# A change to a kernel

A Trainium2 kernel in raw Bass. Each change is traced through the code before it is run; then its result is given, and at the end why.

## The inputs

From the reference program:

~~~python
kernel_name = 'mk_adaln_d1_jaxref_r8_3e5533'
~~~

The reference program's inputs, by name, type and shape:

~~~text
L0_attn_x: float32 [2, 1024, 128]
L0_attn_Wq: float32 [256, 128]
L0_attn_Wk: float32 [256, 128]
L0_attn_Wv: float32 [1024, 128]
L0_attn_Wk_enc: float32 [256, 128]
L0_attn_Wv_enc: float32 [1024, 128]
L0_attn_Wout: float32 [128, 1024]
L0_ffn_W1: float32 [8, 128, 512]
L0_ffn_b1: float32 [8, 512]
L0_ffn_W2: float32 [8, 512, 128]
L0_ffn_b2: float32 [8, 128]
L0_ffn_Wr: float32 [128, 8]
L0_ffn_br: float32 [8]
L0_c: float32 [2, 128]
L0_wmod: float32 [128, 768]
~~~

## The kernel

This version passes the check below. Parts that the changes do not touch are left out, as marked.

~~~python
from contextlib import ExitStack
import concourse.bass as bass
from concourse import mybir
F32 = mybir.dt.float32
F16 = mybir.dt.float16
BF16 = mybir.dt.bfloat16
ACT = mybir.ActivationFunctionType
ALU = mybir.AluOpType
AX = mybir.AxisListType
P = 128
B, N, D = 2, 1024, 128
H, FD, HD = 16, 16, 64
ENC = 64
E, PF = 8, 512
PT = PF // P
TILES = B * N // P
BT = N // P
PAIRS = H // 2
NP = B * PAIRS
# ... lines 20 to 26 stand in the diff
SQ_BIAS = 2.0 ** -0.5
A_BUFS = 4
S_BUFS = 2
LAG = 3
def _units():
    first = lambda s: [(0, 512, s, 0, 0), (512, 384, s, 1, 128), (896, 128, s, 3, 384)]
    full = lambda s, j: [(0, 512, s, j, 512), (512, 512, s, j + 1, 512)]
    last = lambda s: [(0, 512, s, 4, 512), (512, 384, s, 5, 640), (896, 128, s, 7, 896)]
    mid = [(0, 256, 0, 2, 256), (256, 256, 0, 6, 768), (512, 256, 1, 2, 256), (768, 256, 1, 6, 768)]
    enc = [(0, 512, None, "enc", 0), (512, 512, None, "enc", 512)]
    return [enc, first(0), first(1), mid, full(0, 0), full(0, 2), last(0), full(1, 0), full(1, 2), last(1)]
UNITS = _units()
NU = len(UNITS)
# ... lines 40 to 42 left out
def adaln_block(nc, x, wqkT, wvT, woT, w1, b1T, w2, b2, wr, br, cT, wmod, ident, half_count, before, out):
    ctx = ExitStack()
    with ctx:
        def sb(name, shape, dt):
            return ctx.enter_context(nc.sbuf_tensor(name, shape, dt))
        def sem(name):
            return ctx.enter_context(nc.semaphore(name))
        xs = sb("xs", [P, TILES, D], F32)
        hTf = sb("hTf", [P, TILES * P], F32)
        hh = sb("hh", [P, TILES * P], F16)
        hl = sb("hl", [P, TILES * P], F16)
        ch = sb("ch", [P, TILES * P], F16)
        cl = sb("cl", [P, TILES * P], F16)
        WA = 3 * 256 + 3 * 1024
        wah = sb("wah", [P, WA], F16)
        wal = sb("wal", [P, WA], F16)
        Q0, K0, KE0, V0, VE0, O0 = 0, 256, 512, 768, 768 + 1024, 768 + 2048
# ... lines 60 to 63 left out
        C = sb("C", [P, NP, BT, 2, HD + 1], F32)
        vst = sb("vst", [P, 2, PAIRS, 2 * VW], F16)
        id32 = sb("id32", [P, P], F32)
        arena = sb("arena", [P, 49152 // 4], F32)
        def view(byte, shape, dt):
            n = 1
            for s in shape:
                n *= s
            size = n * (4 if dt == F32 else 2)
            a = arena[:, byte // 4:(byte + size) // 4]
            if dt != F32:
                a = a.bitcast(dt)
            if len(shape) > 1:
                names = "abcd"[:len(shape)]
                a = a.rearrange(f"p ({' '.join(names)}) -> p {' '.join(names)}",
                                **{n_: s for n_, s in zip(names, shape)})
            return a
        xn = view(0, [TILES, D], F32)
        wst = view(8192, [WA], F32)
        wms = view(8192 + WA * 4, [6 * D], F32)
        cums = view(8192 + WA * 4 + 6 * D * 4, [N], F32)
        ffs = view(32768, [E * PF], F32)
# ... lines 86 to 95 stand in the diff
        tmp = [view(16384 + 512 * i, [D], F32) for i in range(2)]
        xn2 = view(24576, [TILES, D], F32)
        G = [view(8192 * i, [PT, 512], F32) for i in range(2)]
        Glo = [view(16384 + 4096 * i, [PT, 512], F16) for i in range(2)]
        acc = view(32768, [TILES, D], F32)
# ... lines 101 to 107 stand in the diff
        scT = sb("scT", [P, B], F32)
        scb = view(30720, [B, P], F32)
        modT = sb("modT", [P, 4, B], F32)
        gate = sb("gate", [P, 4, P], F32)
# ... lines 112 to 123 stand in the diff
        mx = sb("mx", [P, TILES], F32)
        wts = view(40960, [TILES, 32], F32)
        wT = view(43008, [4, P], F32)
        ps = ctx.enter_context(nc.psum_tensor("ps", [P, 8, 512], F32))
        Sb = [ps[:, 2 * i:2 * i + 2, :].rearrange("p a b -> p (a b)") for i in range(2)]
        sQ = nc.dram_tensor("scratch_q", [B, P, PAIRS, N], F16, kind="Internal").ap()
# ... lines 130 to 142 stand in the diff
        hh_done = sem("hh_done"); hl_done = sem("hl_done")
        scan_done = sem("scan_done"); chi_done = sem("cum_hi"); clo_done = sem("cum_lo")
        prj_ps = sem("projection_products"); prj_hi = sem("projection_hi"); prj_out = sem("projection_out")
        prj_free = sem("projection_bank_free")
        v_stored = [sem("v_stored_even"), sem("v_stored_odd")]; stacked = [sem("stacked_batch0"), sem("stacked_batch1")]
        enc_ps = sem("enc_products"); enc_hi = sem("enc_hi"); enc_lo = sem("enc_lo")
        slot = [sem("slot0_loaded"), sem("slot1_loaded")]
        s_ready = sem("scores_ready");
        sq_done = sem("squared"); mk_done = sem("masked"); lo_done = sem("a_lo_done")
        av_done = sem("a_buffers_free_and_units_done")
        y_free = sem("y_bank_free")
        z_done = sem("z_done"); an_done = sem("normalized"); at_ps = sem("attn_transposed")
        at_hi = sem("attnT_hi"); at_lo = sem("attnT_lo"); o_ps = sem("out_products"); g_done = sem("gated")
        x1_done = sem("x1_done")
        sc_ps = sem("router_products"); rt = sem("router_step"); exp_done = sem("exp_done")
        w_ready = sem("expert_weights_ready"); wt_ps = sem("weights_transposed"); wt_done = sem("wT_done")
        up_ps = sem("up_products"); g_ok = sem("gelu_done"); glo = sem("gelu_lo"); up_free = sem("g_buffer_free")
        dn_ps = sem("down_products"); acc_done = sem("accumulated"); b2_ps = sem("b2_products")
        fin_done = sem("final_done"); out_done = sem("out_stored"); fstep = sem("final_step")
        prj_c = sem("running_sums_out"); count_done = sem("half_counts_in_C"); chain = sem("vector_chain"); z0 = sem("den_ready"); dn_free = sem("down_bank_free")
        TOTAL_PRJ = 5 * 4
        def part_at(name, c, g):
            return plain[name][:, bass.ds(c // 2, 1), g, bass.ds((c % 2) * 512, 512)].rearrange("p a t -> p (a t)")
        def sums_at(c, i, half):
            at = C[:, bass.ds((c // 2) * PAIRS + 4 * half, 4), bass.ds((c % 2) * CT + i, 1), :, 0:HD]
            return at.rearrange("p n a s e -> p (n a) s e")
        block = ctx.enter_context(nc.Block())
        @block.sync
        def _(sp):
            sp.dma_start(cs[:], cT).then_inc(ld_c, 16)
# ... lines 173 to 179 stand in the diff
            sp.dma_start(wst[:, O0:WA], woT).then_inc(ld_wa, 16)
            sp.dma_start(ffs, w1).then_inc(ld_w1, 16)
            for dst, src in ((hc[:], half_count), (wrs[:], wr), (b1s[:], b1T)):
                sp.dma_start(dst, src).then_inc(ld_k, 16)
            sp.dma_start(brs[:], br.partition_broadcast(P)).then_inc(ld_k, 16)
            sp.wait_ge(ff_split, 2)
            sp.dma_start(ffs, w2).then_inc(ld_w2, 16)
            def store_v(c):
                for i in range(CT):
                    sp.wait_ge(prj_out, 12 * c + 4 + 2 * (i + 1))
# ... lines 190 to 202 stand in the diff
                    for s in range(2):
# ... lines 204 to 230 stand in the diff
            sp.dma_start(bef, before).then_inc(ld_b2, 16)
            for q in range(4):
                sp.dma_start(b2s[32 * q:32 * q + E, :], b2).then_inc(ld_b2, 16)
            with sp.Fori(0, NP // 2 - 1) as it:
                for hf in range(2):
                    sp.wait_ge(av_done, it * (2 * NU) + (NU * (hf + 1) + A_BUFS))
                    load(it * 2 + (hf + 2), hf)
            with sp.Fori(0, CH) as c:
                sp.wait_ge(fin_done, c + 1)
                sp.dma_start(out[bass.ds(c * CT, CT)].rearrange("t p d -> p t d"), acc[:, bass.ds(c * CT, CT), :]).then_inc(out_done, 16)
            sp.wait_ge(out_done, 16 * CH)
        @block.gpsimd
        def _(gp):
            for hf in range(2):
                gp.memset(vst[:, hf].rearrange("p a (s v) -> p a s v", s=2)[:, :, :, HD:HD + 1], 1.0)
                gp.memset(vencst[:, hf, :, HD:HD + 1], 1.0)
                gp.memset(vencst[:, hf, :, VW - 1:VW], 0.0)
                gp.memset(vst[:, hf].rearrange("p a (s v) -> p a s v", s=2)[:, :, :, VW - 1:VW], 0.0)
            gp.memset(sqb[:], SQ_BIAS).then_inc(setup_done, 1)
            for n, (ready, hi, lo) in enumerate(((ld_w1, w1h[:].rearrange("p e f -> p (e f)"), w1l[:].rearrange("p e f -> p (e f)")),
                                                 (ld_w2, w2h[:].rearrange("p e a d -> p (e a d)"), w2l[:].rearrange("p e a d -> p (e a d)")))):
                gp.wait_ge(ready, 16)
                gp.tensor_scalar(hi, ffs, 1.0, 0.0, ALU.mult, ALU.add).then_inc(ff_split, 1)
                gp.wait_ge(ff_split, 2 * n + 1)
# ... lines 255 to 260 stand in the diff
            def squared(it, k):
                gp.wait_ge(sq_done, it * (2 * NU) + (k + 1))
                gp.sem_inc(pool_turn, 1)
            with gp.Fori(0, NP // 2) as it:
                for k in range(2 * NU):
                    a = A32[k % A_BUFS]
                    kk = k % NU
                    if kk == 0:
                        squared(it, k)
                        gp.tensor_scalar(a, a, 1.0, 0.5, ALU.mult, ALU.add).then_inc(mk_done, 1)
                    elif kk == 3:
                        squared(it, k)
                        tri(a.rearrange("p (b c) -> p b c", b=4)[:, :, 0:P], 4).then_inc(mk_done, 1)
                    elif kk in MASKED:
# ... lines 275 to 286 stand in the diff
        @block.scalar
        def _(act):
            act.wait_ge(ld_c, 32)
            nc.scalar.activation(scT[:], cs[:], ACT.Silu).then_inc(silu_done, 1)
            def stddev(k):
                act.wait_ge(var_done, k)
                nc.scalar.activation(rs[:, 1, :], rs[:, 0, :], ACT.Sqrt).then_inc(std_done, 1)
            def hidden_hi(k):
                with act.Fori(0, CH) as c:
                    act.wait_ge(hTf_done, CH * k + c + 1)
                    nc.scalar.activation(hh[:, bass.ds(c * 512, 512)], hTf[:, bass.ds(c * 512, 512)], ACT.Copy).then_inc(hh_done, 1)
            stddev(1)
            act.wait_ge(ld_wa, 48)
            nc.scalar.activation(wah[:], wst, ACT.Copy).then_inc(wa_hi, 1)
            hidden_hi(0)
# ... lines 302 to 307 stand in the diff
            act.sem_inc(prj_c, 8)
            with act.Fori(0, CH) as c:
                for u in range(TOTAL_PRJ):
                    act.wait_ge(prj_ps, c * TOTAL_PRJ + (u + 1))
                    bank = ps[:, u % 4, :]
                    if u < 4:
                        dst = part_at(("qh", "kh")[u // 2], c, u % 2)
                        nc.scalar.activation(dst, bank, ACT.Copy).then_inc(prj_hi, 1)
                    elif u < 12:
                        i, half = (u - 4) // 2, u % 2
                        if half == 0:
                            act.wait_ge(v_stored[i % 2], c * 32 + 16 * (i // 2 + 1))
                        dst = vst[:, i % 2, 4 * half:4 * half + 4].rearrange("p a (s v) -> p a s v", s=2)[:, :, :, 0:HD]
                        nc.scalar.activation(dst, bank.rearrange("p (a s e) -> p a s e", a=4, s=2), ACT.Copy).then_inc(prj_hi, 1)
                    else:
# ... lines 323 to 338 stand in the diff
                    act.wait_ge(s_ready, it * (2 * NU) + (k + 1))
                    act.wait_ge(av_done, it * (2 * NU) + (k + 1))
                    nc.scalar.activation(A32[k % A_BUFS], Sb[k % S_BUFS], ACT.Square, bias=sqb[:, 0:1],
                                         scale=SQ_SCALE).then_inc(sq_done, 1)
            with act.Fori(0, BT) as t:
                for b in range(B):
                    act.wait_ge(at_ps, t * 2 + (b + 1) + 2)
                    act.wait_ge(o_ps, t * 2 + (b + 1))
                    nc.scalar.activation(aTh[b].rearrange("p a t -> p (a t)"), Sb[b], ACT.Copy).then_inc(at_hi, 1)
# ... lines 348 to 353 left out
            act.sem_inc(g_ok, PT)
            with act.Fori(0, CH) as c:
                for e in range(E):
                    act.wait_ge(dn_ps, c * E + (e + 1))
                    for pt in range(PT):
                        act.wait_ge(up_ps, c * (E * PT) + (e * PT + pt + 1))
                        nc.scalar.activation(G[e % 2][:, pt, :], ps[:, pt, :], ACT.Gelu_apprx_tanh,
                                             bias=b1s[:, e, pt:pt + 1]).then_inc(g_ok, 1)
        @block.vector
        def _(v):
            step = [0]
            def link(ins):
                step[0] += 1
                ins.then_inc(chain, 1)
                v.wait_ge(chain, step[0])
            v.wait_ge(silu_done, 1)
# ... lines 370 to 378 stand in the diff
                v.wait_ge(agg_done, TILES * (k + 1))
                nc.vector.tensor_scalar(rs[:, 0, :], mv[:, :, 1], LN_EPS, None, ALU.add).then_inc(var_done, 1)
                v.wait_ge(var_done, k + 1)
                v.wait_ge(std_done, k + 1)
                link(nc.vector.reciprocal(rs[:, 2, :], rs[:, 1, :]))
                link(nc.vector.tensor_tensor(rs[:, 3, :], rs[:, 2, :], rs[:, 2, :], ALU.mult))
                link(nc.vector.tensor_tensor(rs[:, 3, :], rs[:, 3, :], rs[:, 0, :], ALU.mult))
                link(nc.vector.tensor_scalar(rs[:, 3, :], rs[:, 3, :], -0.5, 1.5, ALU.mult, ALU.add))
                link(nc.vector.tensor_tensor(rs[:, 2, :], rs[:, 2, :], rs[:, 3, :], ALU.mult))
            def normalise(k, dst):
                for t in range(TILES):
                    last = nc.vector.tensor_scalar(dst[:, t, :], xs[:, t, :], mv[:, t, 0:1], rs[:, 2, t:t + 1],
                                                   ALU.subtract, ALU.mult)
                    if t % CT == CT - 1:
                        last.then_inc(xn_done, 1)
            def modulate(k):
                for c in range(CH):
                    v.wait_ge(tr_done, CH * k + c + 1)
                    b = c // 2
                    nc.vector.tensor_scalar(hTf[:, 512 * c:512 * c + 512], ps[:, 4 + c % 2, :],
                                            modT[:, 2 * k + 1, b:b + 1], modT[:, 2 * k, b:b + 1],
                                            ALU.mult, ALU.add).then_inc(hTf_done, 1)
            def hidden_lo(k):
                with v.Fori(0, CH) as c:
                    v.wait_ge(hh_done, CH * k + c + 1)
                    nc.vector.tensor_tensor(hl[:, bass.ds(c * 512, 512)], hTf[:, bass.ds(c * 512, 512)],
                                            hh[:, bass.ds(c * 512, 512)], ALU.subtract).then_inc(hl_done, 1)
# ... lines 406 to 412 left out
            link(nc.vector.scalar_tensor_tensor(out=gate[:], in0=gtmp, scalar=-1.0, in1=gate[:],
                                                op0=ALU.add, op1=ALU.mult))
            link(nc.vector.tensor_scalar(gate[:], gate[:], 0.25, None, ALU.max))
            link(nc.vector.scalar_tensor_tensor(out=gate[:], in0=gtmp, scalar=-1.0, in1=gate[:],
                                                op0=ALU.add, op1=ALU.mult))
# ... lines 418 to 421 left out
            nc.vector.tensor_tensor(wal[:], wst, wah[:], ALU.subtract).then_inc(wa_lo, 1)
            hidden_lo(0)
            for b in range(B):
                v.wait_ge(hTf_done, 2 * b + 2)
                if b > 0:
                    v.wait_ge(clo_done, b)
                nc.vector.tensor_tensor_scan(cums, hTf[:, N * b:N * b + N], hTf[:, N * b:N * b + N], 0.0,
                                             ALU.add, ALU.bypass).then_inc(scan_done, 1)
# ... lines 430 to 435 stand in the diff
            last.then_inc(count_done, 1)
            v.wait_ge(setup_done, 1)
            with v.Fori(0, CH) as c:
                for u in range(12):
                    bank = ps[:, u % 4, :]
                    if u < 4:
                        v.wait_ge(prj_hi, c * 12 + (u + 1))
                        hi = part_at(("qh", "kh")[u // 2], c, u % 2)
                        lo = part_at(("ql", "kl")[u // 2], c, u % 2)
                        nc.vector.tensor_tensor(lo, bank, hi, ALU.subtract).then_inc(prj_out, 1)
                    elif u < 12:
                        i, half = (u - 4) // 2, u % 2
                        v.wait_ge(prj_hi, c * 12 + (u + 1))
# ... lines 449 to 467 stand in the diff
                    v.wait_ge(mk_done, it * (2 * (len(MASKED) + 1)) + n)
                else:
                    v.wait_ge(sq_done, it * (2 * NU) + (k + 1))
                a = A32[k % A_BUFS]
                hi = a.bitcast(BF16).rearrange("p (n two) -> p n two", two=2)[:, :, 1]
                nc.vector.tensor_tensor(Alo[k % A_BUFS], a, hi, ALU.subtract).then_inc(lo_done, 1)
            def evacuate(it, k):
                hf = k // NU
                v.wait_ge(av_done, it * (2 * NU) + (k + 1 + A_BUFS))
                for s, half in DONE_AFTER[k % NU]:
                    acc_c = C[:, bass.ds(it * 2 + hf, 1), 4 * half:4 * half + 4, s, :].rearrange("p a t e -> p (a t) e")
                    y = ps[:, 4 + 2 * s + half, 0:4 * (HD + 1)].rearrange("p (t e) -> p t e", t=4)
                    nc.vector.tensor_tensor(acc_c, y, acc_c, ALU.add).then_inc(y_free, 1)
            v.sem_inc(y_free, 4)
            with v.Fori(0, NP // 2) as it:
                for k in range(2 * NU):
                    low(it, k)
                    if k >= 2 and (k - 2) % NU in DONE_AFTER:
                        evacuate(it, k - 2)
# ... lines 487 to 501 stand in the diff
                                            ALU.subtract).then_inc(at_lo, 1)
                for b in range(B):
                    xt = xs[:, bass.ds(t + BT * b, 1), :].rearrange("p a d -> p (a d)")
                    v.wait_ge(o_ps, t * 2 + (b + 1) + 2)
# ... lines 506 to 512 stand in the diff
            hidden_lo(1)
            v.wait_ge(ld_b2, 16 * 5)
            v.wait_ge(sc_ps, 1)
            sc = sco
            link(nc.vector.tensor_tensor(sc, ps[:, 6, 0:TILES * E].rearrange("p (t e) -> p t e", e=E),
                                         brs[:, None, :].to_broadcast([P, TILES, E]), ALU.add))
            gt = cmp2[:, 0:TILES]
            eq = cmp2[:, TILES:2 * TILES]
            other = sc[:, :, None, :].to_broadcast([P, TILES, E, E])
            own = sc[:, :, :, None].to_broadcast([P, TILES, E, E])
            nc.vector.tensor_tensor(gt, other, own, ALU.is_gt)
            link(nc.vector.tensor_tensor(eq, other, own, ALU.is_equal))
            for t in range(TILES):
                last = nc.vector.tensor_tensor(eq[:, t], eq[:, t], bef, ALU.mult)
            link(last)
            link(nc.vector.tensor_tensor(gt, gt, eq, ALU.add))
# ... lines 529 to 532 left out
            nc.vector.tensor_tensor(rk, sc, mx[:, :, None].to_broadcast([P, TILES, E]), ALU.subtract).then_inc(rt, 1)
# ... lines 534 to 538 left out
            nc.vector.tensor_tensor(wts[:, :, 0:E], rk, mx[:, :, None].to_broadcast([P, TILES, E]), ALU.mult).then_inc(w_ready, 1)
            v.wait_ge(wt_ps, 1)
            nc.vector.tensor_copy(wT.rearrange("p a t -> p (a t)"), ps[:, 6, :]).then_inc(wt_done, 1)
            v.wait_ge(b2_ps, 1)
            nc.vector.tensor_copy(acc.rearrange("p (q i) d -> p i q d", i=4),
                                  ps[:, 0:4, :].rearrange("p i (q d) -> p i q d", d=D)).then_inc(acc_done, 1)
            v.wait_ge(acc_done, 1)
            v.sem_inc(dn_free, 2)
            with v.Fori(0, CH) as c:
                def accumulate(e):
                    v.wait_ge(dn_ps, c * E + (e + 1) + 2)
                    v.wait_ge(dn_free, c * E + (e + 2))
                    for i in range(CT):
                        at = acc[:, bass.ds(c * CT + i, 1), :].rearrange("p a d -> p (a d)")
# ... lines 553 to 557 left out
                for e in range(E):
                    for j in range(2):
                        v.wait_ge(g_ok, c * (E * PT) + (e * PT + 2 * j + 2 + PT))
                        g = G[e % 2][:, 2 * j:2 * j + 2, :]
                        hi = g.bitcast(BF16).rearrange("p a (n two) -> p a n two", two=2)[:, :, :, 1]
                        nc.vector.tensor_tensor(Glo[e % 2][:, 2 * j:2 * j + 2, :], g, hi, ALU.subtract).then_inc(glo, 1)
# ... lines 564 to 567 left out
                at = acc[:, bass.ds(c * CT, CT), :]
                row = gate[:, bass.ds(c // 2 + 2, 1), :].to_broadcast([P, CT, D])
                nc.vector.tensor_tensor(at, at, row, ALU.mult).then_inc(fstep, 1)
                v.wait_ge(fstep, c + 1)
                nc.vector.tensor_tensor(at, at, xs[:, bass.ds(c * CT, CT), :], ALU.add).then_inc(fin_done, 1)
        @block.tensor
        def _(pe):
            mm = nc.tensor.matmul
            def three(dst, sh, sl, mh, ml):
                mm(dst, sh, mh, start=True, stop=False)
                mm(dst, sh, ml, start=False, stop=False)
                return mm(dst, sl, mh, start=False, stop=True)
            def transposes(k, src):
                for c in range(CH):
                    pe.wait_ge(xn_done, CH * k + c + 1)
                    if c >= 2:
                        pe.wait_ge(hTf_done, CH * k + c - 1)
                    for i in range(CT):
                        last = nc.tensor.transpose(ps[:, 4 + c % 2, i * P:(i + 1) * P], src[:, CT * c + i, :], id32[:])
                    last.then_inc(tr_done, 1)
            pe.wait_ge(ld_c, 32)
            pe.wait_ge(silu_done, 1)
            for m, col in enumerate((0, 1, 3, 4)):
                mm(ps[:, 6, 2 * m:2 * m + 2], wms[:, col * D:(col + 1) * D], scT[:], start=True, stop=True)
            pe.wait_ge(scb_done, 1)
            for m, col in enumerate((2, 5)):
                for b in range(B):
                    last = mm(ps[:, 7, (2 * m + b) * D:(2 * m + b + 1) * D], scb[:, b, :], wms[:, col * D:(col + 1) * D],
                              start=True, stop=True)
            last.then_inc(mod_ps, 1)
            pe.wait_ge(ld_k, 16 * 5)
            transposes(0, xn)
# ... lines 600 to 605 stand in the diff
                        pe.wait_ge(prj_c, c * 8 + (u + 5))
                    elif u < 16:
                        pe.wait_ge(prj_out, c * 12 + (u - 3))
                    else:
                        pe.wait_ge(prj_c, c * 8 + (u - 15 + 8))
                    bank = ps[:, u % 4, :]
                    if u < 4:
                        w = Q0 + P * u
                        last = three(bank, wah[:, w:w + P], wal[:, w:w + P],
                                     hh[:, bass.ds(c * 512, 512)], hl[:, bass.ds(c * 512, 512)])
                    else:
                        i, w = ((u - 4) % 8) // 2, V0 + 512 * (u % 2)
                        xh, xl = (hh, hl) if u < 12 else (ch, cl)
# ... lines 619 to 661 stand in the diff
                pe.wait_ge(lo_done, it * (2 * NU) + (k + 1))
                if kk == 0:
                    for n, (s, half) in enumerate(GROUPS[:3]):
                        pe.wait_ge(y_free, it * 8 + (4 * hf + n + 1))
                        products(hf, k, [(512 * half + P * m, s, "enc", 4 * half + m) for m in range(4)], True)
                    return
                blocks = [(off + P * m, s, j, q0 // P + m) for off, w, s, j, q0 in UNITS[kk] for m in range(w // P)]
                last = products(hf, k, blocks, False)
                if kk == 1:
                    s, half = GROUPS[3]
                    pe.wait_ge(y_free, it * 8 + (4 * hf + 4))
                    last = products(hf, k - 1, [(512 * half + P * m, s, "enc", 4 * half + m) for m in range(4)], True)
                last.then_inc(av_done, 2 if kk == 1 else 1)
            pe.sem_inc(av_done, A_BUFS)
            for k in range(LAG):
                scores(0, k)
            with pe.Fori(0, NP // 2 - 1) as it:
                for k in range(2 * NU):
                    scores(it, k + LAG)
                    weighted(it, k)
            for k in range(2 * NU):
                if k + LAG < 2 * NU:
                    scores(NP // 2 - 1, k + LAG)
                weighted(NP // 2 - 1, k)
            pe.sem_inc(at_ps, 2)
# ... lines 687 to 693 stand in the diff
                                                   an[b][:, 2 * p:2 * p + 2, :].rearrange("p s e -> p (s e)"), id32[:])
                    last.then_inc(at_ps, 1)
                for b in range(B):
                    pe.wait_ge(at_lo, t * 2 + (b + 1) + 2)
                    pe.wait_ge(g_done, t * 2 + (b + 1))
                    bank = ps[:, 4 + b, 0:D]
                    for p in range(PAIRS):
                        w = slice(O0 + D * p, O0 + D * (p + 1))
                        mm(bank, aTh[b][:, p, :], wah[:, w], start=p == 0, stop=False)
                        mm(bank, aTh[b][:, p, :], wal[:, w], start=False, stop=False)
                        last = mm(bank, aTl[b][:, p, :], wah[:, w], start=False, stop=p == PAIRS - 1)
                    last.then_inc(o_ps, 1)
            transposes(1, xn2)
            pe.wait_ge(hTf_done, 2 * CH)
            for t in range(TILES):
# ... lines 709 to 719 left out
            pe.wait_ge(hl_done, 2 * CH)
            pe.wait_ge(ff_split, 4)
            pe.sem_inc(dn_ps, 2)
            with pe.Fori(0, CH) as c:
                def up(e):
                    for pt in range(PT):
                        pe.wait_ge(g_ok, c * (E * PT) + (e * PT + pt + 1))
                        w = slice(P * pt, P * (pt + 1))
                        three(ps[:, pt, :], w1h[:, e, w], w1l[:, e, w], hh[:, bass.ds(c * 512, 512)],
                              hl[:, bass.ds(c * 512, 512)]).then_inc(up_ps, 1)
                def down(e):
                    pe.wait_ge(dn_free, c * E + (e + 1))
                    pe.wait_ge(glo, c * (2 * E) + (2 * e + 2))
                    hi = G[e % 2].bitcast(BF16).rearrange("p a (n two) -> p a n two", two=2)[:, :, :, 1]
# ... lines 734 to 782 left out
~~~

## The check

Each version is built for the chip and then run in the instruction-level simulator with its race detector on. The run must end, and the outputs must be finite and agree with the reference within bounds. A version can fail by a data race, a semaphore race, a deadlock, NaN or inf, wrong values, a read of memory that it has not written, or a refusal by the build. The simulator fills memory that was never written with NaN and refuses most reads of bytes that still belong to an earlier tile.

## Change 1, to the kernel above

~~~diff
--- before.py
+++ after.py
@@ -20,7 +20,7 @@
 CH = 4
 CT = TILES // CH
 VW = 130
-VROW = (2 * BT + 1) * VW
+VROW = 2 * (BT + 1) * VW
 EPS = 1e-12
 LN_EPS = 1e-5
 SQ_SCALE = 0.25 * 2.0 ** -0.5
@@ -86,10 +86,11 @@
         plain = {n_: view(8192 * i, [B, 2, N], F16) for i, n_ in enumerate(("qh", "ql", "kh", "kl"))}
         A32 = [view(4096 * i, [1024], F32) for i in range(A_BUFS)]
         Alo = [view(16384 + 2048 * i, [1024], F16) for i in range(A_BUFS)]
-        SLOT = 9088
-        qS = [view(24576 + SLOT * i, [N], F16) for i in range(2)]
-        kS = [view(24576 + SLOT * i + 2048, [N + P], F16) for i in range(2)]
-        vS = [view(24576 + SLOT * i + 4352, [VROW], F16) for i in range(2)]
+        SLOT = 2 * (N + 2 * N + P + VROW)
+        SLOT0 = 49152 - 1024 - 2 * SLOT
+        qS = [view(SLOT0 + SLOT * i, [N], F16) for i in range(2)]
+        kS = [view(SLOT0 + SLOT * i + 2 * N, [2 * N + P], F16) for i in range(2)]
+        vS = [view(SLOT0 + SLOT * i + 2 * (3 * N + P), [VROW], F16) for i in range(2)]
         an = [view(4096 * i, [H, HD], F32) for i in range(2)]
         aTh = [view(8192 + 2048 * i, [PAIRS, P], F16) for i in range(2)]
         aTl = [view(12288 + 2048 * i, [PAIRS, P], F16) for i in range(2)]
@@ -101,7 +102,7 @@
         kenc_sb = hTf[:, 0:N].bitcast(F16).rearrange("p (b c s g t) -> p b c s g t", b=B, c=2, s=2, g=2)
         kenc = [[[kenc_sb[:, b, part, s] for s in range(2)] for part in range(2)] for b in range(B)]
         vencst = sb("vencst", [P, B, PAIRS, VW], F16)
-        stats = view(30720 + 1024, [TILES, 6], F32)
+        stats = view(20480, [TILES, 6], F32)
         mv = sb("mv", [P, TILES, 2], F32)
         rs = sb("rs", [P, 4, TILES], F32)
         cs = sb("cs", [P, B], F32)
@@ -112,12 +113,12 @@
         gtmp = view(8192 + WA * 4 + 6 * D * 4, [4, P], F32)
         hc = sb("hc", [P, BT], F32)
         sqb = sb("sqb", [P, 1], F32)
-        zr = sb("zr", [P, 2, H], F32)
+        zr = view(18432, [NP, BT, 2], F32)
         wrs = sb("wrs", [P, E], F32)
         brs = sb("brs", [P, E], F32)
-        bef = view(45568, [E, E], F32)
+        bef = view(48640, [E, E], F32)
         b1s = sb("b1s", [P, E, PT], F32)
-        b2s = view(45056, [D], F32)
+        b2s = view(48128, [D], F32)
         sco = view(0, [TILES, E], F32)
         rk = view(512, [TILES, E], F32)
         cmp2 = arena[:, 4096:4096 + 2048].rearrange("p (a b c) -> p a b c", a=2 * TILES, b=E)
@@ -130,13 +131,13 @@
         sK = nc.dram_tensor("scratch_k", [B, P, PAIRS, N], F16, kind="Internal").ap()
         sKE = nc.dram_tensor("scratch_k_enc", [B, P, PAIRS, P], F16, kind="Internal").ap()
         sV = nc.dram_tensor("scratch_v", [NP, P, VROW], F16, kind="Internal").ap()
-        ld_c = sem("c_loaded"); ld_x = sem("x_loaded"); ld_wa = sem("attn_weights_loaded")
+        ld_c = sem("c_loaded"); ld_x = [sem(f"x_loaded{q}") for q in range(CH)]; ld_wa = sem("attn_weights_loaded")
         ld_w1 = sem("w1_loaded"); ld_w2 = sem("w2_loaded"); ld_k = sem("consts_loaded"); ld_b2 = sem("b2_loaded")
         silu_done = sem("silu_done"); scb_done = sem("silu_broadcast")
         mod_ps = sem("mod_products"); mod_done = sem("mod_evacuated")
         gate_step = sem("gate_step"); gate_done = sem("gate_done")
         wa_hi = sem("wa_hi"); wa_lo = sem("wa_lo"); ff_split = sem("ffn_split")
-        setup_done = sem("setup_done"); kenc_zero = sem("kenc_zeroed"); pool_turn = sem("pool_turn")
+        setup_done = sem("setup_done"); kenc_zero = sem("kenc_zeroed"); pool_turn = sem("pool_turn"); enc_stored = sem("encoder_stored"); slot_zeroed = sem("slots_zeroed")
         st_done = sem("bn_stats_done"); agg_done = sem("bn_aggr_done")
         var_done = sem("var_plus_eps"); std_done = sem("std_done"); rstd_step = sem("rstd_step")
         xn_done = sem("xn_done"); tr_done = sem("transposed"); hTf_done = sem("hTf_done")
@@ -173,7 +174,7 @@
             sp.dma_start(wms, wmod).then_inc(ld_c, 16)
             for q in range(4):
                 sp.dma_start(xs[:, CT * q:CT * q + CT, :],
-                             x[CT * q:CT * q + CT].rearrange("t p d -> p t d")).then_inc(ld_x, 16)
+                             x[CT * q:CT * q + CT].rearrange("t p d -> p t d")).then_inc(ld_x[q], 16)
             sp.dma_start(id32[:], ident).then_inc(ld_k, 16)
             sp.dma_start(wst[:, 0:V0], wqkT).then_inc(ld_wa, 16)
             sp.dma_start(wst[:, V0:O0], wvT).then_inc(ld_wa, 16)
@@ -190,13 +191,6 @@
                     b, t = c // 2, CT * (c % 2) + i
                     sp.dma_start(sV[PAIRS * b:PAIRS * (b + 1), :, 2 * VW * t:2 * VW * (t + 1)].rearrange("n p v -> p n v"),
                                  vst[:, i % 2]).then_inc(v_stored[i % 2], 16)
-            def store_stack(b):
-                for name, dst, rows in (("qh", sQ, (0, 2)), ("ql", sQ, (1, 3)), ("kh", sK, (0, 1)), ("kl", sK, (2, 3))):
-                    for s in range(2):
-                        for r in rows:
-                            to = dst[b, 64 * s + 16 * r:64 * s + 16 * r + 16].rearrange("i (k g) t -> k i (g t)", g=2)
-                            sp.dma_start(to, plain[name][64 * s:64 * s + 64, b].rearrange("p g t -> p (g t)"))\
-                              .then_inc(stacked[b], 16)
             def store_encoder(b):
                 sp.wait_ge(enc_lo, 2 * b + 1)
                 for part, rows in ((0, (0, 1)), (1, (2, 3))):
@@ -204,27 +198,33 @@
                         for r in rows:
                             to = sKE[b, 64 * s + 16 * r:64 * s + 16 * r + 16].rearrange("i (k g) t -> k i (g t)", g=2)
                             sp.dma_start(to, kenc[b][part][s][64 * s:64 * s + 64].rearrange("p g t -> p (g t)"))\
-                              .then_inc(stacked[b], 16)
+                              .then_inc(enc_stored, 16)
                 sp.wait_ge(enc_lo, 2 * b + 2)
-                sp.dma_start(sV[PAIRS * b:PAIRS * (b + 1), :, 2 * VW * BT:VROW].rearrange("n p v -> p n v"), vencst[:, b]).then_inc(stacked[b], 16)
+                for s in range(2):
+                    rows, col = slice(64 * s, 64 * s + 64), VW * (2 * BT + s)
+                    sp.dma_start(sV[PAIRS * b:PAIRS * (b + 1), rows, col:col + VW].rearrange("n p v -> p n v"),
+                                 vencst[rows, b]).then_inc(enc_stored, 16)
             sp.sem_inc(v_stored[0], 16)
             sp.sem_inc(v_stored[1], 16)
+            store_encoder(0)
+            store_encoder(1)
             for c in range(CH):
                 store_v(c)
-                if c % 2:
-                    store_stack(c // 2)
-            store_encoder(0)
-            store_encoder(1)
             def load(n, hf):
-                for dst, src in ((qS[hf], sQ), (kS[hf][:, 0:N], sK), (kS[hf][:, N:N + P], sKE)):
-                    at = src[bass.ds(n // PAIRS, 1), :, bass.ds(n % PAIRS, 1), :]
+                lo, hi, V2 = slice(0, 64), slice(64, P), 2 * VW * BT
+                for dst, src, rows in ((qS[hf], sQ, slice(0, P)), (kS[hf][lo, 0:N], sK, lo), (kS[hf][hi, N:2 * N], sK, hi),
+                                       (kS[hf][:, 2 * N:], sKE, slice(0, P))):
+                    at = src[bass.ds(n // PAIRS, 1), rows, bass.ds(n % PAIRS, 1), :]
                     sp.dma_start(dst, at.rearrange("a p n t -> (a p) (n t)")).then_inc(slot[hf], 16)
-                sp.dma_start(vS[hf], sV[bass.ds(n, 1)].rearrange("a p t -> (a p) t")).then_inc(slot[hf], 16)
-            STACK = 16 * (16 + 8 + 1)
+                for rows, c0, c1 in ((slice(0, P), 0, V2), (lo, V2, V2 + VW), (hi, V2 + VW, V2 + 2 * VW)):
+                    sp.dma_start(vS[hf][rows, c0:c1], sV[bass.ds(n, 1), rows, c0:c1].rearrange("a p t -> (a p) t"))\
+                      .then_inc(slot[hf], 16)
+            sp.wait_ge(enc_stored, 16 * B * (8 + 2))
+            sp.wait_ge(slot_zeroed, 1)
             for hf in range(2):
                 sp.wait_ge(v_stored[hf], 16 * (TILES // 2 + 1))
             for b in range(B):
-                sp.wait_ge(stacked[b], STACK)
+                sp.wait_ge(stacked[b], 16 * 16)
             sp.wait_ge(ff_split, 4)
             load(0, 0)
             load(1, 1)
@@ -255,6 +255,24 @@
                 gp.tensor_tensor(lo, ffs, hi, ALU.subtract).then_inc(ff_split, 1)
             gp.wait_ge(clo_done, B)
             gp.memset(hTf[:, 0:N], 0.0).then_inc(kenc_zero, 1)
+            def store_stack(b):
+                for name, dst, rows in (("qh", sQ, (0, 2)), ("ql", sQ, (1, 3)), ("kh", sK, (0, 1)), ("kl", sK, (2, 3))):
+                    for s in range(2):
+                        for r in rows:
+                            to = dst[b, 64 * s + 16 * r:64 * s + 16 * r + 16].rearrange("i (k g) t -> k i (g t)", g=2)
+                            gp.dma_start(to, plain[name][64 * s:64 * s + 64, b].rearrange("p g t -> p (g t)"))\
+                              .then_inc(stacked[b], 16)
+            for b in range(B):
+                gp.wait_ge(prj_out, 12 * (2 * b + 1) + 4)
+                store_stack(b)
+            for b in range(B):
+                gp.wait_ge(stacked[b], 16 * 16)
+            for hf in range(2):
+                gp.memset(kS[hf][64:P, 0:N], 0.0)
+                gp.memset(kS[hf][0:64, N:2 * N], 0.0)
+                gp.memset(vS[hf][64:P, 2 * VW * BT:2 * VW * BT + VW], 0.0)
+                last = gp.memset(vS[hf][0:64, 2 * VW * BT + VW:VROW], 0.0)
+            last.then_inc(slot_zeroed, 1)
             def tri(ap, blocks):
                 return nc.gpsimd.affine_select(out=ap, in_=ap, compare_op=ALU.is_ge, fill=0.0, base=0,
                                                pattern=[[0, blocks], [1, P]], channel_multiplier=-1)
@@ -275,12 +293,12 @@
                         squared(it, k)
                         tri(a.rearrange("p (b c) -> p b c", b=2)[:, :, 0:P], 2)
                         tri(a[:, 896:1024].rearrange("p (b c) -> p b c", b=1), 1).then_inc(mk_done, 1)
-            gp.sem_inc(an_done, 2)
+            gp.wait_ge(z_done, 1)
             with gp.Fori(0, BT) as t:
                 for b in range(B):
-                    gp.wait_ge(z_done, t * 2 + (b + 1))
                     src = C[:, PAIRS * b:PAIRS * (b + 1), bass.ds(t, 1), :, 0:HD].rearrange("p n a s e -> p (n a) s e")
-                    zz = zr[:, b, :].rearrange("p (n s) -> p n s", s=2)[:, :, :, None].to_broadcast([P, PAIRS, 2, HD])
+                    zz = zr[:, PAIRS * b:PAIRS * (b + 1), bass.ds(t, 1), :].rearrange("p n a s -> p (n a) s")[:, :, :, None]\
+                        .to_broadcast([P, PAIRS, 2, HD])
                     gp.wait_ge(at_ps, t * 2 + (b + 1))
                     gp.sem_inc(pool_turn, 1)
                     gp.tensor_tensor(an[b].rearrange("p (n s) e -> p n s e", s=2), src, zz, ALU.mult).then_inc(an_done, 1)
@@ -302,6 +320,16 @@
             for b in range(B):
                 act.wait_ge(scan_done, b + 1)
                 nc.scalar.activation(ch[:, N * b:N * b + N], cums, ACT.Copy, scale=0.5).then_inc(chi_done, 1)
+            act.wait_ge(kenc_zero, 1)
+            for b in range(B):
+                act.wait_ge(enc_ps, 2 * b + 1)
+                for s in range(2):
+                    nc.scalar.activation(kenc_sb[:, b, 0, s, :, 64 * s:64 * s + 64],
+                                         ps[:, 4, 0:128].rearrange("p (g t) -> p g t", g=2), ACT.Copy).then_inc(enc_hi, 1)
+                act.wait_ge(enc_ps, 2 * b + 2)
+                for s in range(2):
+                    nc.scalar.activation(vencst[64 * s:64 * s + 64, b, :, 0:HD],
+                                         ps[64 * s:64 * s + 64, 5, :].rearrange("p (a e) -> p a e", e=HD), ACT.Copy).then_inc(enc_hi, 1)
             act.wait_ge(setup_done, 1)
             act.wait_ge(clo_done, B)
             act.wait_ge(count_done, 1)
@@ -323,16 +351,6 @@
                         i, half = (u - 12) // 2, u % 2
                         nc.scalar.activation(sums_at(c, i, half), bank.rearrange("p (a s e) -> p a s e", a=4, s=2),
                                              ACT.Copy).then_inc(prj_c, 1)
-            act.wait_ge(kenc_zero, 1)
-            for b in range(B):
-                act.wait_ge(enc_ps, 2 * b + 1)
-                for s in range(2):
-                    nc.scalar.activation(kenc_sb[:, b, 0, s, :, 64 * s:64 * s + 64],
-                                         ps[:, 4, 0:128].rearrange("p (g t) -> p g t", g=2), ACT.Copy).then_inc(enc_hi, 1)
-                act.wait_ge(enc_ps, 2 * b + 2)
-                for s in range(2):
-                    nc.scalar.activation(vencst[64 * s:64 * s + 64, b, :, 0:HD],
-                                         ps[64 * s:64 * s + 64, 5, :].rearrange("p (a e) -> p a e", e=HD), ACT.Copy).then_inc(enc_hi, 1)
             nc.scalar.preload_act_table(ACT.Square)
             with act.Fori(0, NP // 2) as it:
                 for k in range(2 * NU):
@@ -370,9 +388,10 @@
             nc.vector.tensor_copy(scb, scT[:, :, None].to_broadcast([P, B, P])).then_inc(scb_done, 1)
             def statistics(k):
                 if k == 0:
-                    v.wait_ge(ld_x, 16 * CH)
-                for t in range(TILES):
-                    nc.vector.bn_stats(stats[:, t, :], xs[:, t, :]).then_inc(st_done, 1)
+                    for t in range(TILES):
+                        if t % CT == 0:
+                            v.wait_ge(ld_x[t // CT], 16)
+                        nc.vector.bn_stats(stats[:, t, :], xs[:, t, :]).then_inc(st_done, 1)
                 for t in range(TILES):
                     v.wait_ge(st_done, TILES * k + t + 1)
                     nc.vector.bn_aggr(mv[:, t, :], stats[:, t, :]).then_inc(agg_done, 1)
@@ -430,6 +449,19 @@
                 v.wait_ge(chi_done, b + 1)
                 nc.vector.scalar_tensor_tensor(out=cl[:, N * b:N * b + N], in0=cums, scalar=0.5,
                                                in1=ch[:, N * b:N * b + N], op0=ALU.mult, op1=ALU.subtract).then_inc(clo_done, 1)
+            for b in range(B):
+                v.wait_ge(enc_hi, 4 * b + 2)
+                for s in range(2):
+                    last = nc.vector.tensor_tensor(kenc_sb[:, b, 1, s, :, 64 * s:64 * s + 64],
+                                                   ps[:, 4, 0:128].rearrange("p (g t) -> p g t", g=2),
+                                                   kenc_sb[:, b, 0, s, :, 64 * s:64 * s + 64], ALU.subtract)
+                last.then_inc(enc_lo, 1)
+                v.wait_ge(enc_hi, 4 * b + 4)
+                for s in range(2):
+                    last = nc.vector.tensor_tensor(vencst[64 * s:64 * s + 64, b, :, HD + 1:2 * HD + 1],
+                                                   ps[64 * s:64 * s + 64, 5, :].rearrange("p (a e) -> p a e", e=HD),
+                                                   vencst[64 * s:64 * s + 64, b, :, 0:HD], ALU.subtract)
+                last.then_inc(enc_lo, 1)
             v.wait_ge(ld_k, 16 * 5)
             for n in range(NP):
                 last = nc.vector.tensor_copy(C[:, n, :, :, HD], hc[:, :, None].to_broadcast([P, BT, 2]))
@@ -449,19 +481,6 @@
                         pair = vst[:, i % 2, 4 * half:4 * half + 4].rearrange("p a (s v) -> p a s v", s=2)
                         nc.vector.tensor_tensor(pair[:, :, :, HD + 1:2 * HD + 1], bank.rearrange("p (a s e) -> p a s e", a=4, s=2),
                                                 pair[:, :, :, 0:HD], ALU.subtract).then_inc(prj_out, 1)
-            for b in range(B):
-                v.wait_ge(enc_hi, 4 * b + 2)
-                for s in range(2):
-                    last = nc.vector.tensor_tensor(kenc_sb[:, b, 1, s, :, 64 * s:64 * s + 64],
-                                                   ps[:, 4, 0:128].rearrange("p (g t) -> p g t", g=2),
-                                                   kenc_sb[:, b, 0, s, :, 64 * s:64 * s + 64], ALU.subtract)
-                last.then_inc(enc_lo, 1)
-                v.wait_ge(enc_hi, 4 * b + 4)
-                for s in range(2):
-                    last = nc.vector.tensor_tensor(vencst[64 * s:64 * s + 64, b, :, HD + 1:2 * HD + 1],
-                                                   ps[64 * s:64 * s + 64, 5, :].rearrange("p (a e) -> p a e", e=HD),
-                                                   vencst[64 * s:64 * s + 64, b, :, 0:HD], ALU.subtract)
-                last.then_inc(enc_lo, 1)
             def low(it, k):
                 if k % NU in MASKED or k % NU == 0:
                     n = sum(1 for j in range(k + 1) if j % NU in MASKED or j % NU == 0)
@@ -487,15 +506,11 @@
                 evacuate(it, 2 * NU - 1)
             v.sem_inc(at_lo, 2)
             v.sem_inc(g_done, 2)
+            v.wait_ge(y_free, 4 * NP + 4)
+            nc.vector.tensor_scalar(zr[:], C[:, :, :, :, HD], EPS, None, ALU.add).then_inc(z0, 1)
+            v.wait_ge(z0, 1)
+            nc.vector.reciprocal(zr[:], zr[:]).then_inc(z_done, 1)
             with v.Fori(0, BT) as t:
-                for b in range(B):
-                    den = C[:, PAIRS * b:PAIRS * (b + 1), bass.ds(t, 1), :, HD].rearrange("p n a s -> p (n a) s")
-                    if b == 0:
-                        v.wait_ge(y_free, 4 * NP + 4)
-                    v.wait_ge(an_done, t * 2 + (b + 1))
-                    nc.vector.tensor_scalar(zr[:, b, :].rearrange("p (n s) -> p n s", s=2), den, EPS, None, ALU.add).then_inc(z0, 1)
-                    v.wait_ge(z0, t * 2 + (b + 1))
-                    nc.vector.reciprocal(zr[:, b, :], zr[:, b, :]).then_inc(z_done, 1)
                 for b in range(B):
                     v.wait_ge(at_hi, t * 2 + (b + 1))
                     nc.vector.tensor_tensor(aTl[b].rearrange("p a t -> p (a t)"), Sb[b], aTh[b].rearrange("p a t -> p (a t)"),
@@ -506,7 +521,8 @@
                     nc.vector.tensor_tensor(tmp[b], ps[:, 4 + b, 0:D], gate[:, b, :], ALU.mult).then_inc(g_done, 1)
                     v.wait_ge(g_done, t * 2 + (b + 1) + 2)
                     nc.vector.tensor_tensor(xt, xt, tmp[b], ALU.add).then_inc(x1_done, 1)
-            v.wait_ge(x1_done, TILES)
+                    v.wait_ge(x1_done, t * 2 + (b + 1))
+                    nc.vector.bn_stats(stats[:, bass.ds(t + BT * b, 1), :].rearrange("p a d -> p (a d)"), xt).then_inc(st_done, 1)
             statistics(1)
             normalise(1, xn2)
             modulate(1)
@@ -600,6 +616,20 @@
             pe.wait_ge(wa_lo, 1)
             pe.wait_ge(hl_done, CH)
             pe.wait_ge(clo_done, B)
+            for b in range(B):
+                if b:
+                    pe.wait_ge(enc_lo, 2 * b - 1)
+                t = slice(N * b, N * b + ENC)
+                for g in range(2):
+                    w = slice(KE0 + P * g, KE0 + P * (g + 1))
+                    last = three(ps[:, 4, ENC * g:ENC * (g + 1)], wah[:, w], wal[:, w], hh[:, t], hl[:, t])
+                last.then_inc(enc_ps, 1)
+                if b:
+                    pe.wait_ge(enc_lo, 2 * b)
+                for s in range(2):
+                    w = slice(VE0 + 512 * s, VE0 + 512 * (s + 1))
+                    last = three(ps[64 * s:64 * s + 64, 5, :], hh[:, t], hl[:, t], wah[:, w], wal[:, w])
+                last.then_inc(enc_ps, 1)
             with pe.Fori(0, CH) as c:
                 for u in range(TOTAL_PRJ):
                     if u < 4:
@@ -619,43 +649,27 @@
                         last = three(bank, xh[:, bass.ds(c * 512 + P * i, P)], xl[:, bass.ds(c * 512 + P * i, P)],
                                      wah[:, w:w + 512], wal[:, w:w + 512])
                     last.then_inc(prj_ps, 1)
-            for b in range(B):
-                if b:
-                    pe.wait_ge(enc_lo, 2 * b - 1)
-                t = slice(N * b, N * b + ENC)
-                for g in range(2):
-                    w = slice(KE0 + P * g, KE0 + P * (g + 1))
-                    last = three(ps[:, 4, ENC * g:ENC * (g + 1)], wah[:, w], wal[:, w], hh[:, t], hl[:, t])
-                last.then_inc(enc_ps, 1)
-                if b:
-                    pe.wait_ge(enc_lo, 2 * b)
-                for s in range(2):
-                    w = slice(VE0 + 512 * s, VE0 + 512 * (s + 1))
-                    last = three(ps[64 * s:64 * s + 64, 5, :], hh[:, t], hl[:, t], wah[:, w], wal[:, w])
-                last.then_inc(enc_ps, 1)
             def scores(it, k):
                 hf, unit = (k // NU) % 2, UNITS[k % NU]
                 if k % NU == 0:
-                    pe.wait_ge(slot[hf], it * 64 + 64 * (1 + k // (2 * NU)))
+                    pe.wait_ge(slot[hf], it * 112 + 112 * (1 + k // (2 * NU)))
                 if k >= S_BUFS:
                     pe.wait_ge(sq_done, it * (2 * NU) + (k + 1 - S_BUFS))
                 for off, w, s, j, q0 in unit:
-                    rows = slice(0, P) if j == "enc" else slice(64 * s, 64 * s + 64)
-                    cols = slice(N, N + P) if j == "enc" else slice(P * j, P * (j + 1))
-                    last = mm(Sb[k % S_BUFS][:, off:off + w], kS[hf][rows, cols], qS[hf][rows, q0:q0 + w], start=True, stop=True)
+                    col = 2 * N if j == "enc" else N * s + P * j
+                    last = mm(Sb[k % S_BUFS][:, off:off + w], kS[hf][:, col:col + P], qS[hf][:, q0:q0 + w], start=True, stop=True)
                 last.then_inc(s_ready, 1)
             def products(hf, k, blocks, first):
                 a = A32[k % A_BUFS]
                 hi = a.bitcast(BF16).rearrange("p (n two) -> p n two", two=2)[:, :, 1]
                 for n, (off, s, j, i) in enumerate(blocks):
                     y = ps[:, 4 + 2 * s + i // 4, (i % 4) * (HD + 1):(i % 4 + 1) * (HD + 1)]
-                    rows = slice(64 * s, 64 * s + 64) if j == "enc" else slice(0, P)
-                    t = 2 * VW * BT if j == "enc" else VW * (2 * j + s)
-                    vv = vS[hf][rows, t:t + VW]
+                    t = VW * (2 * (BT if j == "enc" else j) + s)
+                    vv = vS[hf][:, t:t + VW]
                     one = dict(start=False, stop=True, skip_group_check=True)
-                    mm(y, hi[rows, off:off + P], vv[:, 0:HD + 1], start=first and n == 0, stop=True, skip_group_check=True)
-                    mm(y[:, 0:HD], hi[rows, off:off + P], vv[:, HD + 1:2 * HD + 1], **one)
-                    last = mm(y, Alo[k % A_BUFS][rows, off:off + P], vv[:, 0:HD + 1], **one)
+                    mm(y, hi[:, off:off + P], vv[:, 0:HD + 1], start=first and n == 0, stop=True, skip_group_check=True)
+                    mm(y[:, 0:HD], hi[:, off:off + P], vv[:, HD + 1:2 * HD + 1], **one)
+                    last = mm(y, Alo[k % A_BUFS][:, off:off + P], vv[:, 0:HD + 1], **one)
                 return last
             def weighted(it, k):
                 hf, kk = k // NU, k % NU
@@ -687,7 +701,7 @@
             pe.sem_inc(o_ps, 2)
             with pe.Fori(0, BT) as t:
                 for b in range(B):
-                    pe.wait_ge(an_done, t * 2 + (b + 1) + 2)
+                    pe.wait_ge(an_done, t * 2 + (b + 1))
                     pe.wait_ge(at_lo, t * 2 + (b + 1))
                     for p in range(PAIRS):
                         last = nc.tensor.transpose(Sb[b][:, P * p:P * (p + 1)],
~~~

### Trace

**Step 1. The hunks in order.**
- Constants: `VROW` goes from 2210 to 2 × 9 × 130 = 2340.
- Arena slots: new `SLOT`/`SLOT0`; `kS` gets 2N + P columns.
- `stats` moves from byte 31744 to byte 20480.
- `zr` moves into the arena at 18432 as [NP, BT, 2]; `bef` moves to 48640, `b2s` to 48128.
- Semaphores: `ld_x` becomes four; `enc_stored` and `slot_zeroed` are new.
- sync: x loads use `ld_x[q]`; `store_stack` leaves; encoder stores move first; `load` issues seven DMAs.
- gpsimd: takes `store_stack`, zeroes half slots, waits `z_done` once.
- scalar, vector, tensor: encoder blocks move ahead of the projection loop.
- vector: `statistics(0)` waits per chunk; the second `bn_stats` moves into the output loop; denominators are computed at once.
- tensor: scores and products use all 128 rows; the slot wait steps by 112; the `an_done` wait loses 2.

**Step 2. Do the slots fit?** `SLOT` = 2 × (1024 + 2048 + 128 + 2340) = 11080 bytes. `SLOT0` = 49152 − 1024 − 22160 = 25968. Slot 0 is 25968..37048 and slot 1 is 37048..48128. `Alo` ends at 16384 + 4 × 2048 = 24576, below slot 0. `vS` starts at offset 6400 and takes 4680 bytes, ending at 11080. `b2s` fills 48128..48640 and `bef` 48640..48896, inside 49152. All offsets divide by 4, so the layout closes.

**Step 3. Does the moved `stats` share bytes with a live tile?** It is `view(20480, [TILES, 6], F32)`: 16 × 6 × 4 = 384 bytes, 20480..20864. With `WA` = 768 + 3072 = 3840, `wst = view(8192, [WA], F32)` covers 8192..23552. `O0` = 2816, so `wst[:, O0:WA]` covers 8192 + 11264 = 19456 up to 23552. The new `stats` is columns 3072..3168 of `wst`, inside the woT part. The old place, 31744, lay past `wst`, `wms` (to 26624), `cums` (to 30720) and `scb` (to 31744).

**Step 4. Does something order the two writers?** On sync, `sp.dma_start(wst[:, O0:WA], woT).then_inc(ld_wa, 16)` follows plain loads, with no wait before it in the printed lines. On vector, `statistics(0)` runs `v.wait_ge(ld_x[t // CT], 16)` and then `nc.vector.bn_stats(stats[:, t, :], xs[:, t, :])`. Before it stands `v.wait_ge(silu_done, 1)`, which follows `ld_c`. Neither wait covers `ld_wa`. Could queue order close it, since x loads are issued before woT? That would only put x first; it does not put the woT write before or after the `bn_stats` write. The Trainium skill's DMA page says that completion is not FIFO per issuing engine and that only the completion semaphore shows data landed. The reader `act.wait_ge(ld_wa, 48)` is on scalar, and scalar's preceding `stddev(1)` puts that reader after the statistics. So the DMA writes and the `bn_stats`/`bn_aggr` accesses of 20480..20864 on 128 partitions are unordered. This is a data race on every schedule; woT may also replace statistics before `bn_aggr`, or the reverse.

**Step 5. Is the late `statistics(1)` ordered?** The output loop writes tile `t + BT * b` with counts in the order 0, 8, 1, 9, and so on. Tile 7 (t = 7, b = 0) is the fifteenth, count 16 + 15 = 31. The aggregation of tile 7 waits `st_done` ≥ 16 × 1 + 7 + 1 = 24. Tile 1 is third, count 19, against a wait of 18. At tile 7 the wait does not cover the write that it reads. The Trainium skill's Vector page states that the pipeline drain does not make a same-engine read after write safe. Other instructions stand between, so the hardware gap is large, but the wait names the wrong count; this is a second, later suspicion.

**Step 6. Stack stores and zeroing.** `kl` is 24576..32768 and overlaps slot 0. `store_stack` issues 4 × 2 × 2 = 16 DMAs, total 256, and gpsimd waits `stacked[b]` ≥ 16 × 16 before its memsets. Sync waits the same and `slot_zeroed`. The slot tails over `ffs` were last read by gpsimd's own split, on the same cores and partitions. That overlap is write after read within each core's own partitions, and the `stacked` waits put two DMA rounds between.

**Step 7. Slot counts.** `load` issues 4 + 3 = 7 DMAs, 112 per load. Scores wait `it * 112 + 112`; the look-ahead into the next trip gets 112 more through `k // (2 * NU)`. Loads touch only halves that are not zeroed, so zeros survive reloads. With zeros in the other head's key rows, a full-row product gives one head's scores.

**Step 8. Encoder move.** The stores total B × (8 + 2) × 16 = 320, matching `16 * B * (8 + 2)`. Scalar waits `kenc_zero`, which needs `clo_done` ≥ 2; tensor also waits `clo_done`, so the products come after the hidden halves. Banks 4 and 5 were drained by `modulate(0)`, whose increments precede `hl_done`. Projections use banks 0 to 3. The `vencst` rows split 0..64 and 64..128, and both writers use these rows.

**Step 9. Denominators.** `zr` occupies 18432..19456, within old `Alo` bytes; vector waits `y_free` ≥ 68, after the last products. `tmp` ends at 17408 and `aTl` at 16384, so the loop leaves `zr` alone. The initial `an_done` increment of 2 and the tensor offset of 2 vanish together.

**Step 10. Ranking.** Step 4 is met first, near the start of the kernel, and holds whatever the timing: two writers of the same bytes with no wait. Step 5 comes much later. Corrupted statistics or weights could also give wrong values, but the race detector should report the overlap before any output comparison. The forecast is a data race between the woT load and `bn_stats`.

Verdict before the run: it fails with a data race (chance of passing: 4 in 100).

### Result

The version failed with a data race.

~~~text
RaceCondition: Single-core race (core 0)
WRITE(arena) without proper synchronization with prior op WRITE(arena) that updates attn_weights_loaded to 48, but this WRITE only waited on attn_weights_loaded >= 0. The prior op is SDMA packets on HWDGE queue of SP (qSPDynamicHW) engines 0,1,2,3,4,5,6,7,8,9,10,11,12,13,14,15 (#9 on engine 0).
Prior Instruction I-61 :  SP DMACopy out=[dt.float32@arena_set+4864:[[12288, 128], [1, 1024]]] in=[dt.float32@woT_dram_set:[[1024, 128], [1, 1024]]] queue=qSPDynamicHW mode=Copy oob_is_err=True cce_op=AluOpType.bypass single_packet=False ant_dge_precooked=True  update:S[attn_weights_loaded]+=16
Current Instruction I-1071 : DVE BNStats wait:S[x_loaded0]>=16 out=[dt.float32@arena_set+5120:[[12288, 128], [1, 6]]] in=[dt.float32@xs_set:[[2048, 128], [1, 128]]]  update:S[bn_stats_done]++1
~~~

## Trying a fix

Step 4 found it: the write leading to `attn_weights_loaded` 48 is the woT load (I-61); `BNStats` (I-1071) waits only `x_loaded0`. Byte 31744 is clear of `wst`. Mended too: step 5's count, and `scores` overwriting banks 0 to 3 without awaiting the last `prj_c`.

~~~diff
--- before.py
+++ after.py
@@ -103,5 +103,5 @@
         kenc = [[[kenc_sb[:, b, part, s] for s in range(2)] for part in range(2)] for b in range(B)]
         vencst = sb("vencst", [P, B, PAIRS, VW], F16)
-        stats = view(20480, [TILES, 6], F32)
+        stats = view(30720 + 1024, [TILES, 6], F32)
         mv = sb("mv", [P, TILES, 2], F32)
         rs = sb("rs", [P, 4, TILES], F32)
@@ -394,5 +394,5 @@
                         nc.vector.bn_stats(stats[:, t, :], xs[:, t, :]).then_inc(st_done, 1)
                 for t in range(TILES):
-                    v.wait_ge(st_done, TILES * k + t + 1)
+                    v.wait_ge(st_done, TILES * k + (TILES if k else t + 1))
                     nc.vector.bn_aggr(mv[:, t, :], stats[:, t, :]).then_inc(agg_done, 1)
                 v.wait_ge(agg_done, TILES * (k + 1))
@@ -687,4 +687,5 @@
                     last = products(hf, k - 1, [(512 * half + P * m, s, "enc", 4 * half + m) for m in range(4)], True)
                 last.then_inc(av_done, 2 if kk == 1 else 1)
+            pe.wait_ge(prj_c, 8 * CH + 8)
             pe.sem_inc(av_done, A_BUFS)
             for k in range(LAG):
~~~

Bytes 31744..32128 lie outside `wst` and `ffs`. Later `kl` and `kS[0]` use them, but `bn_aggr` is finished by then, and the second `bn_stats` follows the last `av_done`. Waiting for `st_done` 32 covers every tile of the second pass. `prj_c` reaches 8 + 4 × 8 = 40, so the new tensor wait is reachable and needs nothing later. Left-out lines and the moved pool stores remain the main risk; a pass is likely. Chance of passing: 80 in 100.

The patched version passed the check.

The run confirms that the reported race is gone; the patched version was not run on a chip. Moving `stats` cures it and keeps the change. No run tested the other two edits alone. "Mended too: step 5's count" names no proven fault: the add whose `x1_done` vector awaits at tile 15 follows tile 7's `bn_stats` on the same queue, and that wait comes before the second pass's `bn_aggr`. That edit likely adds order not needed. The `prj_c` wait supplies order that `scores(0, 0)` lacked.

## Why change 1 failed

The deciding rule, from the Trainium skill's DMA page, is that landed data is shown only by the full completion count; issue order on the queue is no substitute. Before the change the place of `stats` protected these lines: `wst` ends at 23552 and `stats` began at 31744, so no wait between the woT load and `bn_stats` was needed.

A chip could be harmed too: the statistics or the output weights can be overwritten, because the code gives the two writers no order.

The trace in hindsight. The forecast was right. Steps 3 and 4 decided it, and their bytes recount correctly.

Step 6 is false in "on the same cores and partitions" and in "within each core's own partitions": the split starts at partition 0, but `gp.memset(kS[hf][64:P, 0:N], 0.0)`, which lies over `ffs` for `hf` 1, starts at 64, so core 0 takes partitions 64 to 79 that core 4 read. No harm follows: the `kenc_zero` memset comes after the split on all partitions, and gpsimd's `prj_out` wait reaches back to its completion through scalar and vector.

Step 5's counts, 31 and 24, are right, but its suspicion likely fails, since tile 15's `x1_done` wait covers tile 7.

A miss, which the message does not report: moving the encoder block ahead of scalar's projection loop takes away the chain through `enc_lo`, the encoder stores and `slot` that put scalar's last bank reads before `scores(0, 0)` and `scores(0, 1)`. Tensor's last `prj_c` wait is 24 + 12 = 36 of 40, so scalar may still read banks 0 to 3. The patched version asks for all 40; that wait has no part in the reported race.

To carry over. When a tile moves within a shared arena, list in bytes every tile that shares bytes with its new place, DMA destinations included, and find what orders the uses of each overlapping pair, directly or through a chain of waits. Where a DMA's write is the earlier of the two uses, that order has to start from a full completion count that covers it, not from issue order on the queue.
